# A change to a kernel

A Trainium2 kernel in raw Bass. Each change is traced through the code before it is run; then its result is given, and at the end why.

## The inputs

The reference program's inputs, by name, type and shape:

~~~text
x: float32 [2, 2048, 512]
ctx_2048: float32 [2, 77, 1024]
mask_BxS2_ik0: int32 [2, 77]
L0_attn_Wq: float32 [512, 512]
L0_attn_Wkv_short: float32 [512, 1024]
L0_attn_Wkv_long: float32 [512, 1024]
L0_attn_Wo: float32 [512, 512]
L0_attn_mix_weight: float32 []
L0_attn_decay_factor: float32 []
L0_xattn_b: float32 [1]
L0_ffn_w_gate: float32 [1408, 512]
L0_ffn_w_up: float32 [1408, 512]
L0_ffn_w_down: float32 [512, 1408]
~~~

## The kernel

This version passes the check below. Parts that the changes do not touch are left out, as marked.

~~~python
from contextlib import ExitStack
import concourse.bass as bass
from concourse import mybir
F32 = mybir.dt.float32
F16 = mybir.dt.float16
I32 = mybir.dt.int32
U32 = mybir.dt.uint32
ALU = mybir.AluOpType
ACT = mybir.ActivationFunctionType
AX = mybir.AxisListType
P = 128
B, L, H = 2, 2048, 512
NH, HD = 16, 32
KT = H // P
BANK = 512
EPS = 1e-5
class Rises:
    def __init__(self, sem, per_pass, step=1, credit=0):
        self.sem, self.per_pass, self.step, self.credit = sem, per_pass, step, credit
    def at(self, n, k):
        return n * (self.per_pass * self.step) + (self.credit * self.per_pass + k) * self.step
    def before(self, n, k):
        return self.at(n, k) - self.per_pass * self.step
def wait_apart(eng, rises, value, passed):
    eng.wait_ge(rises.sem, value)
    eng.sem_inc(passed, 1)
def give_credit(pool, counts):
    for s in counts:
        if s.credit:
            pool.sem_inc(s.sem, s.credit * s.per_pass * s.step)
# ... lines 31 to 36 left out
def f16_parts(x):
    dims = " ".join("abcde"[:len(x.shape) - 1])
    return x.bitcast(F16).rearrange(f"{dims} (s f) -> {dims} s f", s=2)
class Quantiser:
# ... lines 41 to 45 left out
    def __call__(self, n, src, dst, width, done):
# ... lines 47 to 50 left out
        wide = lambda ap: ap[:, 0:blocks].unsqueeze(2).to_broadcast([P, blocks, FP4])
        t, m = dst, m[:, 0:width]
        def link(ins):
            ins.then_inc(sig.sem, 1)
            self.k += 1
            dve.wait_ge(sig.sem, sig.at(n, self.k))
        link(nc.vector.tensor_reduce(amax[:, 0:blocks], by16(src), AX.X, ALU.max, apply_absolute_value=True))
        link(nc.vector.tensor_scalar(scale[:, 0:blocks], amax[:, 0:blocks], 1.0 / 6.0, 1e-12, ALU.mult, ALU.max))
        link(nc.vector.reciprocal(inv[:, 0:blocks], scale[:, 0:blocks]))
        link(nc.vector.scalar_tensor_tensor(by16(t), by16(src), SHADE, wide(inv), ALU.mult, ALU.mult))
        link(nc.vector.tensor_scalar(m.bitcast(U32), t.bitcast(U32), EXPONENT, None, ALU.bitwise_and))
        link(nc.vector.tensor_scalar(m, m, 1.0, ROUNDER, ALU.max, ALU.mult))
        link(nc.vector.tensor_tensor(t, t, m, ALU.add))
# ... lines 64 to 70 stand in the diff
        dist_i = sb("dist_int", [P, 2, P], I32)
# ... lines 72 to 80 stand in the diff
            sp.dma_start(gates[:, 0:1], mix_weight.to_broadcast([P, 1])).then_inc(gate_in, 16)
# ... lines 82 to 90 stand in the diff
            nc.gpsimd.iota(dist_i[:, 1, :], pattern=[[-1, P]], base=0, channel_multiplier=1).then_inc(counted, 1)
            nc.gpsimd.iota(pos_i[:, :], pattern=[[1, L // P]], base=0, channel_multiplier=L // P).then_inc(counted, 1)
        @block.scalar
        def _(act):
            act.wait_ge(gate_in, 32)
            nc.scalar.activation(gates[:, 2:3], gates[:, 0:1], ACT.Exp, scale=-1.0).then_inc(gate_exp, 1)
        @block.vector
        def _(dve):
            done = [0]
            def link(ins):
                ins.then_inc(linked, 1)
                done[0] += 1
                dve.wait_ge(linked, done[0])
            dve.wait_ge(gate_exp, 1)
            link(nc.vector.tensor_scalar_add(gates[:, 2:3], gates[:, 2:3], 1.0))
            link(nc.vector.reciprocal(gates[:, 3:4], gates[:, 2:3]))
            link(nc.vector.tensor_scalar(gates[:, 4:5], gates[:, 3:4], -1.0, 1.0, ALU.mult, ALU.add))
            link(nc.vector.tensor_scalar(gates[:, 5:6], gates[:, 1:2], -1.0, 1.0, ALU.mult, ALU.add))
            link(nc.vector.tensor_scalar(gates[:, 6:7], gates[:, 5:6], -2.0, None, ALU.mult))
            dve.wait_ge(counted, 3)
            link(nc.vector.tensor_copy(dist[:, :, :], dist_i[:, :, :]))
            link(nc.vector.tensor_scalar(dist[:, :, :], dist[:, :, :], 0.0, gates[:, 6:7], ALU.max, ALU.mult))
            link(nc.vector.tensor_copy(kinkA[:, :], dist[:, 0, :]))
            link(nc.vector.tensor_copy(kinkB[:, 0, :], dist[:, 1, :]))
            link(nc.vector.tensor_tensor(kinkB[:, 1, :], dist[:, 1, :], kinkB[:, 0, :], ALU.subtract))
            link(nc.vector.tensor_copy(pos[:, 0, :], pos_i[:, :]))
            link(nc.vector.tensor_scalar(pos[:, 0, :], pos[:, 0, :], gates[:, 5:6], None, ALU.mult))
            link(nc.vector.tensor_copy(pos16[:, 0, :], pos[:, 0, :]))
            link(nc.vector.tensor_tensor(pos[:, 1, :], pos[:, 0, :], pos16[:, 0, :], ALU.subtract))
            link(nc.vector.tensor_copy(pos16[:, 1, :], pos[:, 1, :]))
# ... lines 121 to 127 stand in the diff
QKT = 3 * H // P
VT = 2 * TG
JOBS = 3
EXTRA = FT - B * NG
DOWN_TILES = (6, FT - 6)
JOB_WIDE = max(H, max(DOWN_TILES) * P)
JOB_AT = ((0, 3, 6, 9, 12, 14), (0, 3, 7, 12, 14, 16), (0, 3, 7))
JOB_TURNED = ((4, 7, 10, 13, 16, 18), (5, 8, 11, 15, 17, 19), (5, 8, 11))
MEASURE, NORM = 5, 9
UPSCALE = 64.0
PRODUCTS = ((0, 0), (0, 1), (1, 0))
# ... lines 139 to 145 stand in the diff
        xT = sb("xn_T_parts", [P, 2, KT, 2, GROUP], F16)
        w_parts = sb("w_qkv_parts", [P, 2, KT, 5 * H], F16)
        parts = sb("qk_parts", [P, 4, 2, GROUP], F16)
        v_heads = sb("v_heads", [P, 2, NH, TG, HD], F32)
        raw = sb("w_raw", [P, 3, JOB_WIDE], F32)
        quant = sb("w_quant", [P, 3, JOB_WIDE], F32)
        down_T = sb("w_down_T", [P, 2, max(DOWN_TILES), P], F16)
        scratch = [sb("wq_amax", [P, JOB_WIDE // FP4], F32), sb("wq_scale", [P, JOB_WIDE // FP4], F32),
                   sb("wq_inv", [P, JOB_WIDE // FP4], F32), sb("wq_m", [P, JOB_WIDE], F32)]
        ident = sb("ident_p", [P, P], F32)
        stats = sb("stats_p", [P, TG, 6], F32)
        mv = sb("mean_var_p", [P, TG, 2], F32)
        std = sb("std_p", [P, TG], F32)
        rstd = sb("rstd_p", [P, TG], F32)
        eps = sb("eps_p", [P, 1], F32)
        tp = ps("transposed_p", [P, 2, BANK], F32)
# ... lines 162 to 167 stand in the diff
        stat = Rises(sem("p_stat"), TG)
        aggr = Rises(sem("p_aggr"), TG)
        rooted = Rises(sem("p_rooted"), 1)
        inverted = Rises(sem("p_inverted"), 1)
        normed = Rises(sem("p_normed"), TG)
        turned = Rises(sem("p_turned"), KT)
        copied = Rises(sem("p_copied"), KT, credit=1)
        copied_lo = Rises(sem("p_copied_lo"), KT, credit=1)
        w_hi = sem("p_weights_hi")
        w_lo = sem("p_weights_lo")
        product = Rises(sem("p_product"), QKT + VT, credit=1)
        hi_done = Rises(sem("p_hi"), QKT)
        lo_done = Rises(sem("p_lo"), QKT)
# ... lines 181 to 187 stand in the diff
        w_turned = Rises(sem("w_turned"), JOBS, credit=1)
        w_copied = Rises(sem("w_copied"), JOBS)
        w_copied_lo = Rises(sem("w_copied_lo"), JOBS)
        down_stored = Rises(sem("w_down_stored"), 2, 16, credit=1)
        block = ctx.enter_context(nc.Block())
        scale = float(HD) ** -0.5
        def is_last(n):
            return isinstance(n, int) and n == B * NG - 1
        def count_before(n):
            return EXTRA if is_last(n) else 0
        def jobs(n, u, left):
            first = u * DOWN_TILES[0]
            tiles = [(0, n, w_gate, 0, H), (1, n, w_up, 0, H), (2, n // 2, w_down, first, DOWN_TILES[u] * P)]
            if left < 2:
                tiles += [(u, B * NG + i, (w_gate, w_up)[u], 0, H) for i in range(EXTRA)]
            return tiles
        def turned_to(kind, row, width, part):
            if kind == 2:
                return down_T[:, part, 0:width // P, :]
            return f16_parts(wgu[:, :, :, :])[:, 0:KT, kind, part, bass.ds(row * P, P)]
        def over_groups(eng, group):
            with nc.Fori(0, B * NG // 2 - 1, engines=[eng.engine], hint_back_edge=True) as m:
                for u in range(2):
                    group(m * 2 + u, u, 2)
            for u in range(2):
                group(B * NG - 2 + u, u, 1 - u)
        def bank_free(eng, n, j):
            k = j - 4
            if k < 0:
                t, a = divmod(k + VT, 2)
                s = (vs_done, vl_done)[a]
                eng.wait_ge(s.sem, s.before(n, t + 1))
            elif k < QKT:
                eng.wait_ge(lo_done.sem, lo_done.at(n, k + 1))
            else:
                t, a = divmod(k - QKT, 2)
                s = (vs_done, vl_done)[a]
                eng.wait_ge(s.sem, s.at(n, t + 1))
        @block.sync
        def _(sp):
            def load_job(n, u, left, k):
                _, row, src, first, width = jobs(n, u, left)[k]
                if k >= 3 or not isinstance(n, int) or n > 0:
                    sp.wait_ge(quantised.sem, quantised.at(n, count_before(n) + k - 2))
                sp.dma_start(raw[:, k % 3, 0:width], src[bass.ds(row * P, P), first * P:first * P + width])\
                    .then_inc(raw_in[k % 3].sem, 16)
            def after_product(n, u, left, m):
                for k in range(len(jobs(n, u, left))):
                    if m == min(JOB_AT[left][k] + 2, QKT + VT - 1):
                        if k + 3 < len(jobs(n, u, left)):
                            load_job(n, u, left, k + 3)
                        elif left:
                            load_job(n + 1, 1 - u, 2, k % 3)
                    if k == 2 and m == JOB_TURNED[left][k] + 2:
                        sp.wait_ge(w_copied_lo.sem, w_copied_lo.at(n, count_before(n) + 3))
                        first, count = u * DOWN_TILES[0], DOWN_TILES[u]
                        for part in range(2):
                            sp.dma_start(f16_parts(wd_scr)[:, first:first + count, part, bass.ds(n // 2 * P, P)],
# ... lines 246 to 251 stand in the diff
                    sp.dma_start(xg[:, u, :, :], group_of(x, n + 2)).then_inc(loaded[u].sem, 16)
                for m in range(QKT):
                    sp.wait_ge(lo_done.sem, lo_done.at(n, m + 1))
                    sp.dma_start(qk_scr[m // KT, bass.ds(n // NG, 1), (m % KT) * P:(m % KT + 1) * P, :,
                                        bass.ds(n % NG, 1), :].rearrange("o p two u n -> (o p) (two u) n"),
                                 parts[:, m % 4, :, :]).then_inc(stored[m % 4].sem, 16)
                    after_product(n, u, left, m)
                for m in range(QKT, QKT + VT):
                    after_product(n, u, left, m)
                for a, done in ((0, vs_done), (1, vl_done)):
                    sp.wait_ge(done.sem, done.at(n, TG))
                    dst = v_scr[a, bass.ds(n // NG * NH, NH), :, bass.ds(n % NG * TG, TG), :]
# ... lines 264 to 270 stand in the diff
        def _(pool):
            give_credit(pool, [copied, copied_lo, product, vs_done, vl_done, w_turned, down_stored] + stored + v_stored)
            nc.gpsimd.memset(ident[:, :], 0.0).then_inc(ident0, 1)
            pool.wait_ge(ident0, 1)
            nc.gpsimd.affine_select(out=ident[:, :], in_=ident[:, :], compare_op=ALU.not_equal, fill=1.0, base=0,
                                    pattern=[[-1, P]], channel_multiplier=1).then_inc(consts, 1)
            nc.gpsimd.memset(eps[:, :], EPS).then_inc(consts, 1)
        @block.vector
        def _(dve):
            def measure(n, u):
                dve.wait_ge(loaded[u].sem, loaded[u].at(n // 2, 1))
                for t in range(TG):
# ... lines 283 to 303 left out
            def weight_jobs(n, u, left, m):
                for k, (kind, row, _, _, width) in enumerate(jobs(n, u, left)):
                    if m == JOB_TURNED[left][k]:
                        number = count_before(n) + k
                        wait_apart(dve, w_copied, w_copied.at(n, number + 1), passed)
                        nc.vector.scalar_tensor_tensor(
                            turned_to(kind, row, width, 1), wt[:, 0:width].rearrange("p (c q) -> p c q", q=P), UPSCALE,
                            turned_to(kind, row, width, 0), ALU.mult, ALU.subtract).then_inc(w_copied_lo.sem, 1)
                for k, (_, _, _, _, width) in enumerate(jobs(n, u, left)):
# ... lines 313 to 320 left out
            def group(n, u, left):
# ... lines 322 to 333 left out
                for t in range(TG):
                    j = QKT + 2 * t + 1
                    dve.wait_ge(product.sem, product.at(n, j + 1))
                    if t == 0:
                        dve.wait_ge(v_stored[1].sem, v_stored[1].before(n, 1))
# ... lines 339 to 353 left out
        def _(act):
# ... lines 355 to 361 left out
            def weight_jobs(n, u, left, m):
                for k, (kind, row, _, _, width) in enumerate(jobs(n, u, left)):
                    if m == JOB_TURNED[left][k]:
# ... lines 365 to 368 left out
                        nc.scalar.activation(turned_to(kind, row, width, 0), wt[:, 0:width].rearrange("p (c q) -> p c q", q=P),
                                             ACT.Copy, scale=UPSCALE).then_inc(w_copied.sem, 1)
            def group(n, u, left):
                for m in range(QKT):
# ... lines 373 to 375 left out
                    s = stored[m % 4]
# ... lines 377 to 382 left out
                for t in range(TG):
                    j = QKT + 2 * t
                    act.wait_ge(product.sem, product.at(n, j + 1))
                    if t == 0:
                        act.wait_ge(v_stored[0].sem, v_stored[0].before(n, 1))
# ... lines 388 to 397 left out
            act.wait_ge(consts, 2)
# ... lines 399 to 405 left out
        def _(pe):
            pe.wait_ge(consts, 2)
# ... lines 408 to 414 left out
            def weight_jobs(n, u, left, m):
                for k, (_, _, _, _, width) in enumerate(jobs(n, u, left)):
                    if m == JOB_TURNED[left][k]:
                        number = count_before(n) + k
                        pe.wait_ge(quantised.sem, quantised.at(n, number + 1))
                        if number or not isinstance(n, int) or n > 0:
# ... lines 421 to 454 left out
KB = L // P
NQ = L // BANK
CHUNKS = KB * NQ
UNITS = 4
PASSES = B * NH // 2
PBUF = 8
TURN = 7
PARTS3 = 3 * HD
NPOS = 6
MROW = PARTS3 + NPOS
# ... lines 465 to 467 left out
WEIGH = 10
MIX = 11
BY_POOL = (0, 1, 3, 5, 7, 9, 11, 13, 14)
BY_DMA = ((2, 6, 10), (4, 8, 12, 15))
ADDS = len(BY_POOL) - 1
POURS = [len(blocks) for blocks in BY_DMA]
COUNT_POURED = (14, KB + 3)
COUNT_ADDED = KB + 1
TAKE_SUMS = 5
def adds_until(kb):
    return max(1, BY_POOL.index(kb))
def chunks_of(i):
# ... lines 480 to 486 stand in the diff
        ps = lambda name, shape, dt: ctx.enter_context(nc.psum_tensor(name, shape, dt))
        sem = lambda name: ctx.enter_context(nc.semaphore(name))
        q_op = [sb(f"q_operand{w}", [P, L], F16) for w in range(UNITS)]
        q_up = [sb(f"q_operand_above{w}", [P, L], F16) if w % 2 == 0 else None for w in range(UNITS)]
        k_op = [sb(f"k_operand{w}", [P, L], F16) for w in range(UNITS)]
        v_op = sb("v_operand", [P, UNITS, KB, HD], F32)
        ones = sb("ones", [P, HD], F32)
        probs = sb("probs_T", [P, PBUF, L], F32)
        added_sum = sb("probs_added", [P, 2, L], F32)
        poured_sum = [sb(f"probs_poured{i}", [P, L], F32) for i in range(2)]
        rowmax = sb("rowmax_parts", [P, 2, KB, NQ], F32)
        negmax = sb("negmax", [P, 2, KB], F32)
        maxT = sb("negmax_T", [KB, 2, P], F16)
        oT = sb("o_T", [P, 2, BANK], F32)
        sums = sb("sums_T", [P, BANK], F32)
        inv = sb("sums_inverse", [P, BANK], F32)
        o_w = sb("o_weighed", [P, 2, BANK], F32)
        o_mix = sb("o_mixed", [P, 2, BANK], F32)
        ident = sb("ident_f32", [P, P], F32)
        ident16 = sb("ident_f16", [P, P], F16)
        pa = ps("scores_qk", [P, 3, BANK], F32)
        pb = ps("scores_kq", [P, 2, BANK], F32)
        po = ps("outputs_T", [P, BANK], F32)
        pc = ps("sums", [P, BANK], F32)
# ... lines 511 to 517 stand in the diff
        scoredA = Rises(sem("a_scored_qk"), UNITS * CHUNKS)
        maxed = Rises(sem("a_maxed"), UNITS * (CHUNKS + 1), credit=1)
        turned = Rises(sem("a_max_turned"), UNITS)
        roundm = Rises(sem("a_max_rounded"), UNITS)
        scoredB = Rises(sem("a_scored_kq"), UNITS * CHUNKS)
        expd = Rises(sem("a_exp"), UNITS * CHUNKS, credit=1)
        summed = Rises(sem("a_pv"), UNITS * KB, credit=1)
        added = Rises(sem("a_added"), UNITS * ADDS, credit=1)
        poured = [Rises(sem(f"a_poured{i}"), UNITS * POURS[i], 16) for i in range(2)]
        counted = Rises(sem("a_counted"), UNITS, credit=1)
        counted_poured = [Rises(sem(f"a_counted_poured{i}"), UNITS, credit=1) for i in range(2)]
        taken = Rises(sem("a_o_taken"), UNITS, credit=1)
        sums_out = Rises(sem("a_sums_out"), UNITS, credit=1)
        inverted = Rises(sem("a_inverted"), UNITS * NQ)
        weighed = Rises(sem("a_weighed"), UNITS, credit=1)
        mixed = Rises(sem("a_mixed"), 2)
        stored = [Rises(sem(f"a_stored{p}"), NQ, 16, credit=1) for p in range(2)]
        block = ctx.enter_context(nc.Block())
        def after(w, n, last, steps=1):
# ... lines 537 to 542 stand in the diff
                p, a = divmod(w, 2)
                head = n * 2 + p
                def scr(which, part):
                    return qk_scr[which, bass.ds(head // NH, 1), bass.ds(head % NH * HD, HD), part, :, :]\
                        .rearrange("o d u n -> (o d) (u n)")
                s = opened[w].sem
                for dst in (q_op[w], q_up[w]) if a == 0 else (q_op[w],):
                    for r, part in enumerate((0, 0, 1)):
                        sp.dma_start(dst[r * HD:(r + 1) * HD, :], scr(0, part)).then_inc(s, 16)
                for r, part in enumerate((0, 1, 0)):
# ... lines 553 to 558 stand in the diff
                sp.wait_ge(roundm.sem, roundm.at(n, w + 1))
                for dst in (q_op[w], q_up[w]) if w % 2 == 0 else (q_op[w],):
                    sp.dma_start(dst[MROW:MROW + 1, :], maxT[:, w % 2, :]).then_inc(maxrow[w].sem, 16)
            def store(p, n):
                sp.wait_ge(mixed.sem, mixed.at(n, p + 1))
                for qt in range(NQ):
                    dst = attn_scr[bass.ds(n * 2 + p, 1), :, qt * BANK:(qt + 1) * BANK]
# ... lines 566 to 584 stand in the diff
                    if after(w, n, last):
                        place_max(*after(w, n, last))
                    if w == 0 and not first:
                        store(1, n - 1)
                    if w == 2:
                        store(0, n)
                    if not last:
                        sp.wait_ge(scoredB.sem, scoredB.at(n, (w + 1) * CHUNKS))
                        load(w, n + 1)
            one_pass(0, True, False)
            with nc.Fori(0, (PASSES - 2) // TURN, engines=[sp.engine], hint_back_edge=True) as m:
                for i in range(TURN):
                    one_pass(m * TURN + (i + 1), False, False)
            one_pass(PASSES - 1, False, True)
            store(1, PASSES - 1)
            for s in stored:
                sp.wait_ge(s.sem, s.at(PASSES - 1, s.per_pass))
        @block.gpsimd
        def _(pool):
            give_credit(pool, [maxed, expd, summed, added, counted, taken, sums_out, weighed] + counted_poured + stored)
            nc.gpsimd.memset(ones[:, :], 1.0).then_inc(consts, 1)
            nc.gpsimd.memset(ident[:, :], 0.0).then_inc(chain, 1)
            pool.wait_ge(chain, 1)
            nc.gpsimd.affine_select(out=ident[:, :], in_=ident[:, :], compare_op=ALU.not_equal, fill=1.0, base=0,
# ... lines 609 to 614 stand in the diff
                if b == 1:
                    first = probs[:, 0, :]
                    wait_apart(pool, counted, counted.at(n, w - 1), passed)
                else:
                    first = total
                    wait_apart(pool, added, added.at(n, w * ADDS + adds_until(b) - 1), passed)
                nc.gpsimd.tensor_tensor(total, first, probs[:, b % PBUF, :], ALU.add).then_inc(added.sem, 1)
            def pour(w, n, b, c):
                i = BY_DMA[c].index(b)
                wait_apart(pool, expd, expd.at(n, (w * KB + b + 1) * NQ), passed)
                if i == 0:
                    wait_apart(pool, counted_poured[c], counted_poured[c].at(n, w), passed)
                    nc.gpsimd.dma_start(poured_sum[c][:, :], probs[:, b % PBUF, :]).then_inc(poured[c].sem, 16)
# ... lines 628 to 631 left out
            def one_pass(n):
                for w in range(UNITS):
# ... lines 634 to 639 left out
                for i in range(2):
                    one_pass(m * 2 + i)
        @block.scalar
        def _(act):
            def round_max(w, n):
                act.wait_ge(turned.sem, turned.at(n, w + 1))
                if w >= 2:
                    act.wait_ge(maxrow[w - 2].sem, maxrow[w - 2].at(n, maxrow[w - 2].per_pass))
                elif not isinstance(n, int) or n > 0:
                    s = maxrow[w + 2]
                    act.wait_ge(s.sem, s.before(n, s.per_pass))
                nc.scalar.copy(maxT[:, w % 2, :], pt[0:KB, 0:P]).then_inc(roundm.sem, 1)
            def take_sums(w, n):
# ... lines 653 to 658 stand in the diff
                    back = unit_before(w, n, first)
                    for kb in range(KB):
                        if back and kb == TAKE_SUMS:
                            take_sums(*back)
                        if kb == (TURN_MAX + 2) % KB and after(w, n, last):
                            round_max(*after(w, n, last))
                        u, b = divmod(w * KB + kb - PBUF, KB)
                        act.wait_ge(summed.sem, summed.at(n, u * KB + b + 1))
                        if b in BY_POOL:
                            act.wait_ge(added.sem, added.at(n, u * ADDS + adds_until(b)))
                        elif u >= 0 or not first:
                            c = int(b in BY_DMA[1])
                            act.wait_ge(poured[c].sem, poured[c].at(n, u * POURS[c] + BY_DMA[c].index(b) + 1))
                        for qt in range(NQ):
                            k = (w * KB + kb) * NQ + qt
                            act.wait_ge(scoredB.sem, scoredB.at(n, k + 1))
                            nc.scalar.activation(probs[:, kb % PBUF, qt * BANK:(qt + 1) * BANK], pb[:, k % 2, :], ACT.Exp)\
                                .then_inc(expd.sem, 1)
            one_pass(0, True, False)
            with nc.Fori(0, (PASSES - 2) // TURN, engines=[act.engine], hint_back_edge=True) as m:
                for i in range(TURN):
                    one_pass(m * TURN + (i + 1), False, False)
            one_pass(PASSES - 1, False, True)
# ... lines 682 to 690 stand in the diff
                nc.vector.reduce_max(rowmax[:, w % 2, c // NQ, c % NQ:c % NQ + 1], pa[:, k % 3, :], AX.X)\
                    .then_inc(maxed.sem, 1)
            def negate(w, n):
                dve.wait_ge(maxed.sem, maxed.at(n, (w + 1) * (CHUNKS + 1) - 1))
                nc.vector.tensor_reduce(negmax[:, w % 2, :], rowmax[:, w % 2, :, :], AX.X, ALU.max, negate=True)\
                    .then_inc(maxed.sem, 1)
            for c in range(CHUNKS):
                max_chunk(0, 0, c)
            negate(0, 0)
            for c in range(EARLY):
                max_chunk(1, 0, c)
            def take(w, n):
                dve.wait_ge(summed.sem, summed.at(n, (w + 1) * KB))
# ... lines 704 to 712 left out
            def mix(p, n):
                dve.wait_ge(weighed.sem, weighed.at(n, 2 * p + 2))
                dve.wait_ge(stored[p].sem, stored[p].before(n, NQ))
                nc.vector.tensor_tensor(o_mix[:, p, :], o_w[:, 0, :], o_w[:, 1, :], ALU.add).then_inc(mixed.sem, 1)
            def one_pass(n, first, last):
                for w in range(UNITS):
# ... lines 719 to 730 left out
                            if c == CHUNKS - 1:
                                negate(*unit)
                        if back and i == MIX and back[0] % 2:
                            mix(back[0] // 2, back[1])
            one_pass(0, True, False)
            with nc.Fori(0, (PASSES - 2) // TURN, engines=[dve.engine], hint_back_edge=True) as m:
                for i in range(TURN):
                    one_pass(m * TURN + (i + 1), False, False)
            one_pass(PASSES - 1, False, True)
            end = (UNITS - 1, PASSES - 1)
            for r in range(NQ):
                invert(*end, r)
            weigh(*end)
# ... lines 744 to 751 stand in the diff
                r = tile - chunk * NQ
                if r < 0:
                    return [(0, NQ, 1)]
                if r >= NQ:
                    return [(0, NQ, -1)]
                return [x for x in ((0, r, -1), (r, 1, 0), (r + 1, NQ - 1 - r, 1)) if x[1]]
            def scores_for_max(w, n, c):
                t, kc = divmod(c, NQ)
                k = w * CHUNKS + c
                if c == 0:
                    pe.wait_ge(opened[w].sem, opened[w].at(n, opened[w].per_pass))
                if k >= 3:
                    pe.wait_ge(maxed.sem, maxed.at(n, k - 2 + (k - 3) // CHUNKS))
                else:
                    m = max(j for j in range(UNITS * CHUNKS) if j % 3 == k)
                    pe.wait_ge(maxed.sem, maxed.before(n, m + 1 + m // CHUNKS))
                bank = pa[:, k % 3, :]
                if w % 2:
                    last = score(bank, q_op[w][0:PARTS3, t * P:(t + 1) * P],
                                 k_op[w][0:PARTS3, kc * BANK:(kc + 1) * BANK], True, True)
                else:
                    for i, (r, m, side) in enumerate(runs(t, kc)):
                        q = (q_up if side > 0 else q_op)[w]
                        out = bank[:, r * P:(r + m) * P]
                        last = score(out, q[0:MROW, t * P:(t + 1) * P],
                                     k_op[w][0:MROW, kc * BANK + r * P:kc * BANK + (r + m) * P], i == 0, side != 0)
# ... lines 778 to 780 left out
            def turn_max(w, n):
                pe.wait_ge(maxed.sem, maxed.at(n, (w + 1) * (CHUNKS + 1)))
                if w > 0 or not isinstance(n, int) or n > 0:
                    pe.wait_ge(roundm.sem, roundm.at(n, w))
                nc.tensor.transpose(pt[0:KB, 0:P], negmax[:, w % 2, :], ident[:, :]).then_inc(turned.sem, 1)
            def scores_for_exp(w, n, kb, qt):
# ... lines 787 to 790 left out
                k = k_op[w][0:MROW + 1, kb * P:(kb + 1) * P]
                bank = pb[:, number % 2, :]
                if w % 2:
                    last = score(bank, k, q_op[w][0:MROW + 1, qt * BANK:(qt + 1) * BANK], True, True)
                else:
                    for j, (r, m, side) in enumerate(runs(kb, qt)):
                        q = (q_up if side < 0 else q_op)[w]
                        out = bank[:, r * P:(r + m) * P]
                        last = score(out, k, q[0:MROW + 1, qt * BANK + r * P:qt * BANK + (r + m) * P], j == 0, side != 0)
                        if side == 0:
                            for part in range(2):
                                last = score(out, ident16[:, :], kinkB[:, part, :], False, part == 1)
# ... lines 803 to 811 left out
            def count(src, done, first, last):
                for qt in range(NQ):
                    mm = nc.tensor.matmul(pc[qt * HD:(qt + 1) * HD, :], ones[:, :], src[:, qt * BANK:(qt + 1) * BANK],
# ... lines 815 to 818 left out
                    pe.wait_ge(sums_out.sem, sums_out.at(n, w))
                pe.wait_ge(poured[c].sem, poured[c].at(n, (w + 1) * POURS[c]))
                count(poured_sum[c], counted_poured[c], c == 0, c == 1)
            def count_added(w, n):
                pe.wait_ge(added.sem, added.at(n, (w + 1) * ADDS))
                count(added_sum[:, w % 2, :], counted, False, False)
            def counts(w, n, i):
                for c in range(2):
                    if i == COUNT_POURED[c]:
                        count_poured(w, n, c)
                if i == COUNT_ADDED:
                    count_added(w, n)
# ... lines 831 to 836 stand in the diff
                    scores_for_exp(0, 0, *divmod(c - NQ, NQ))
            def one_pass(n, first, last):
                for w in range(UNITS):
                    ahead, back = after(w, n, last), unit_before(w, n, first)
                    def scores(kb, qt):
                        if kb < KB:
                            scores_for_exp(w, n, kb, qt)
                        elif ahead:
                            scores_for_exp(*ahead, kb - KB, qt)
                    for i in range(KB):
                        distance, chunks = chunks_of(i)
                        unit = after(w, n, last, distance)
# ... lines 849 to 870 left out
            end = (UNITS - 1, PASSES - 1)
# ... lines 872 to 880 left out
NT = B * L // P
# ... lines 882 to 902 left out
class Turns:
    def __init__(self, sem, order, kind):
        self.sem, self.values = sem, {}
# ... lines 906 to 909 left out
    def passed(self, eng, k, n):
        if n >= 0:
            eng.wait_ge(self.sem, self.values[k, n])
class Mark:
    def __init__(self, sem, per_tile=1, step=1):
        self.sem, self.per_tile, self.step = sem, per_tile, step
    def passed(self, eng, n, k=None):
        if n >= 0:
            eng.wait_ge(self.sem, (n * self.per_tile + (self.per_tile if k is None else k)) * self.step)
# ... lines 919 to 923 left out
def finish(nc, x, attn_scr, wo, ctx_in, mask, bias, wgu, wd_scr, out):
    with ExitStack() as ctx:
        sb = lambda name, shape, dt: ctx.enter_context(nc.sbuf_tensor(name, shape, dt))
        ps = lambda name, shape, dt: ctx.enter_context(nc.psum_tensor(name, shape, dt))
        sem = lambda name: ctx.enter_context(nc.semaphore(name))
        wo_sb = sb("wo_sb", [P, KT, H], F32)
        wd = sb("w_down", [P, FT, 2, H], F16)
        ident = sb("identity", [P, P], F32)
        ident16 = sb("identity_f16", [P, P], F16)
        ctx_sb = sb("ctx_sb", [CTX, B, CD], F32)
        kx = sb("kx", [P, B, XH // 2, PAIR], F32)
        mask_i = sb("mask_int", [P, B, CTX], I32)
        mask_f = sb("mask_f", [P, B, CTX], F32)
        bias_f = sb("bias_f", [P, 1], F32)
        mask_x = sb("mask_x", [P, B, XH, CTX], F32)
# ... lines 939 to 962 left out
        x16 = sb("x_parts", [P, 2, H], F16)
        xqT = sb("xq_T", [P, 2, KT, 2, P], F16)
# ... lines 965 to 967 left out
        h16 = sb("hidden_parts", [P, 2, FF], F16)
        hT = sb("hidden_T", [P, FT, 2, P], F16)
# ... lines 970 to 976 left out
        ph = ps("f_hidden_T", [P, 4, 2, P], F16)
        px = ps("f_x_T", [P, KT, 2, P], F16)
# ... lines 979 to 1004 left out
        block = ctx.enter_context(nc.Block())
        @block.sync
        def _(sp):
            sp.dma_start(wo_sb[:, :, :], wo.rearrange("(c p) n -> p c n", p=P)).then_inc(weights, 16)
            sp.dma_start(ctx_sb[:, :, :], ctx_in.rearrange("b s d -> s b d")).then_inc(weights, 16)
            sp.dma_start(mask_i[:, :, :].rearrange("p b s -> p (b s)"),
                         mask.rearrange("(o b) s -> o (b s)", o=1).to_broadcast([P, B * CTX])).then_inc(weights, 16)
            sp.dma_start(bias_f[:, :], bias.rearrange("(o b) -> o b", o=1).to_broadcast([P, 1])).then_inc(weights, 16)
# ... lines 1013 to 1032 left out
        def _(pool):
# ... lines 1034 to 1042 left out
            wide = lambda ap: ap.unsqueeze(2).to_broadcast([P, H // FP4, FP4])
# ... lines 1044 to 1075 left out
        def _(act):
            act.wait_ge(ready, 3)
            for b in range(B):
# ... lines 1079 to 1088 left out
            def normalise(n, i, src):
                shifted[i].passed(act, n)
                nc.scalar.activation(ln[i][:, :], src, ACT.Identity, bias=shift[i][:, 0:1], scale=rstd[i][:, 0:1])\
                    .then_inc(normed[i].sem, 1)
            def slot(kind, n):
# ... lines 1094 to 1117 left out
                elif kind == "copy probs":
                    x_product.passed(act, n - 1)
                    for i, src in enumerate((pt[0:CTX, :], pl[0:CTX, 1, :])):
                        p_turned.passed(act, n, i + 1)
                        nc.scalar.copy(pT[:, i * 4:(i + 1) * 4, :], src.rearrange("p (c q) -> p c q", q=P))\
# ... lines 1123 to 1152 left out
        def _(dve):
            def link(ins, k):
                ins.then_inc(mask_link, 1)
                dve.wait_ge(mask_link, k)
            dve.wait_ge(weights, 64)
            link(nc.vector.tensor_copy(mask_f[:, :, :], mask_i[:, :, :]), 1)
            link(nc.vector.tensor_scalar(mask_f[:, :, :], mask_f[:, :, :], -1.0, 1.0, ALU.mult, ALU.add), 2)
            link(nc.vector.tensor_scalar(mask_f[:, :, :], mask_f[:, :, :], MASKED, bias_f[:, 0:1], ALU.mult, ALU.add), 3)
            for b in range(B):
                link(nc.vector.tensor_copy(mask_x[:, b, :, :], mask_f[:, b, :].unsqueeze(1).to_broadcast([P, XH, CTX])), 4 + b)
            quant_h = [Quantiser(nc, dve, links[i], scratch) for i in range(2)]
            def measure(n, i, src):
                nc.vector.bn_stats(stats[i][:, :], src).then_inc(stat[i].sem, 1)
# ... lines 1166 to 1174 left out
            def slot(kind, n):
# ... lines 1176 to 1183 left out
                elif kind == "softmax":
# ... lines 1185 to 1194 left out
                    nc.vector.tensor_tensor(lg[:, :, :], lg[:, :, :], lmax[:, :].unsqueeze(2).to_broadcast([P, XH, CTX]),
# ... lines 1196 to 1201 left out
                elif kind == "scale cross":
# ... lines 1203 to 1205 left out
                    nc.vector.tensor_tensor(xo[:, :].rearrange("p (h d) -> p h d", d=XD),
                                            pl[:, 0, :].rearrange("p (h d) -> p h d", d=XD),
                                            linv[:, :].unsqueeze(2).to_broadcast([P, XH, XD]), ALU.mult)\
# ... lines 1209 to 1253 left out
        def _(pe):
            pe.wait_ge(weights, 64)
            pe.wait_ge(ready, 3)
            for b in range(B):
# ... lines 1258 to 1262 left out
            def slot(kind, n):
# ... lines 1264 to 1283 left out
                elif kind == "turn probs":
                    exped.passed(pe, n)
                    q_copied.passed(pe, n)
                    for i, dst in enumerate((pt[0:CTX, :], pl[0:CTX, 1, :])):
                        for j in range(4):
                            last = nc.tensor.transpose(dst[:, j * P:(j + 1) * P], lg[:, i * 4 + j, :], ident[:, :])
# ... lines 1290 to 1296 left out
                elif kind == "turn x":
                    x_lo.passed(pe, n)
                    xq_copied.passed(pe, n - 1)
                    for c in range(KT):
                        for part in range(2):
                            last = nc.tensor.transpose(px[:, c, part, :], x16[:, part, c * P:(c + 1) * P], ident16[:, :])
                    last.then_inc(xq_turned.sem, 1)
                elif kind[:7] == "turn h ":
# ... lines 1305 to 1311 left out
                    for j in range(m):
                        for part in range(2):
                            last = nc.tensor.transpose(ph[:, j, part, :], h16[:, part, (c + j) * P:(c + j + 1) * P], ident16[:, :])
# ... lines 1315 to 1346 left out
def kernel(**inputs):
# ... lines 1348 to 1358 left out
    out = nc.dram_tensor("out", (B * L // P, P, H), F32, kind="ExternalOutput").ap()
    qk_scr = nc.dram_tensor("qk_parts_dram", (3, B, H, 2, NG, GROUP), F16, kind="Internal").ap()
    pos_scr = nc.dram_tensor("positions_dram", (8, L), F16, kind="Internal").ap()
    attn_scr = nc.dram_tensor("attention_dram", (B, H, L), F32, kind="Internal").ap()
    x = aps["x"]
    v_scr = nc.dram_tensor("v_dram", (2, B * NH, P, KB, HD), F32, kind="Internal").ap()
# ... lines 1365 to 1367 left out
    with (nc.sbuf_tensor("w_gate_up", [P, KT, 2, FF], F32) as wgu, nc.sbuf_tensor("gates", [P, 8], F32) as gates,
          nc.sbuf_tensor("kink_qk", [P, P], F16) as kinkA, nc.sbuf_tensor("kink_kq", [P, 2, P], F16) as kinkB):
        with ExitStack() as ctx:
            w = ctx.enter_context(nc.sbuf_tensor("w_qkv", [P, KT, 5 * H], F32))
            xg = ctx.enter_context(nc.sbuf_tensor("x_groups", [P, 2, TG, H], F32))
            weights = [ctx.enter_context(nc.semaphore(f"p_weights{i}")) for i in range(5)]
            x_in = [ctx.enter_context(nc.semaphore(f"p_loaded{u}")) for u in range(2)]
            sources = ((aps["L0_attn_Wq"], 0), (wkv_s, 0), (wkv_l, 0), (wkv_s, H), (wkv_l, H))
            loads = [(w[:, :, i * H:(i + 1) * H], src[:, c0:c0 + H].rearrange("(c p) n -> p c n", p=P), weights[i])
                     for i, (src, c0) in enumerate(sources)]
            groups = [(xg[:, u, :, :], group_of(x_groups, u), x_in[u]) for u in range(2)]
            prepare(nc, aps["L0_attn_mix_weight"], aps["L0_attn_decay_factor"], gates, kinkA, kinkB, pos_scr,
# ... lines 1380 to 1382 left out
        attend(nc, qk_scr, v_scr, gates, kinkA, kinkB, pos_scr, attn_scr.rearrange("b (h d) n -> (b h) d n", d=HD))
# ... lines 1384 to 1386 left out
    return r.results[0]["out"].reshape(B, L, H)
~~~

## The check

Each version is built for the chip and then run in the instruction-level simulator with its race detector on. The run must end, and the outputs must be finite and agree with the reference within bounds. A version can fail by a data race, a semaphore race, a deadlock, NaN or inf, wrong values, a read of memory that it has not written, or a refusal by the build. The simulator fills memory that was never written with NaN and refuses most reads of bytes that still belong to an earlier tile. The race detector takes semaphore waits and drains, with what follows from them, as order. Queue order serves between TensorE's matmuls and transposes, except in the row-tile case below; on another engine it does not order a compute instruction's write after an earlier compute instruction's read, whatever the distance. It also counts as data races, when nothing orders them, two engines on one PSUM bank and 32-partition quadrant, reads included; two matmuls from different row tiles of one tiling mode into one bank and quadrant; and two Pool instructions in which different Q7 cores both read or both write the same 16 partitions, the cores being counted from each operand's start partition. A wait on an engine's compute instruction covers its earlier compute instructions. Most reads of SBUF or PSUM bytes last written under another tensor's name are refused, padding included.

## Change 1, to the kernel above

~~~diff
--- before.py
+++ after.py
@@ -64,7 +64,11 @@
         link(nc.vector.tensor_tensor(t, t, m, ALU.subtract))
         last = nc.vector.tensor_tensor(by16(dst), by16(t), wide(scale), ALU.mult)
         last.then_inc(done.sem, 1)
+PENDING = {}
 def prepare(nc, mix_weight, decay_factor, gates, kinkA, kinkB, pos_scr, first_loads):
+    kept = ExitStack()
+    pos16 = kept.enter_context(nc.sbuf_tensor("pos_parts", [P, 8, L // P], F16))
+    PENDING["positions"] = kept, pos16, pos_scr
     with ExitStack() as ctx:
         sb = lambda name, shape, dt: ctx.enter_context(nc.sbuf_tensor(name, shape, dt))
         sem = lambda name: ctx.enter_context(nc.semaphore(name))
@@ -72,9 +76,8 @@
         dist = sb("dist", [P, 2, P], F32)
         pos_i = sb("pos_int", [P, L // P], I32)
         pos = sb("pos", [P, 2, L // P], F32)
-        pos16 = sb("pos_parts", [P, 8, L // P], F16)
         gate_in, gate_exp, counted = sem("c_gate_in"), sem("c_gate_exp"), sem("c_counted")
-        linked, parts_done, stored = sem("c_linked"), sem("c_parts_done"), sem("c_stored")
+        linked = sem("c_linked")
         block = ctx.enter_context(nc.Block())
         @block.sync
         def _(sp):
@@ -82,9 +85,6 @@
             sp.dma_start(gates[:, 1:2], decay_factor.to_broadcast([P, 1])).then_inc(gate_in, 16)
             for dst, src, done in first_loads:
                 sp.dma_start(dst, src).then_inc(done, 16)
-            sp.wait_ge(parts_done, 1)
-            sp.dma_start(pos_scr.rearrange("r (p i) -> p r i", p=P), pos16[:, :, :]).then_inc(stored, 16)
-            sp.wait_ge(stored, 16)
         @block.gpsimd
         def _(pool):
             nc.gpsimd.iota(dist_i[:, 0, :], pattern=[[1, P]], base=0, channel_multiplier=-1).then_inc(counted, 1)
@@ -121,7 +121,7 @@
             link(nc.vector.tensor_tensor(pos16[:, 2, :], pos[:, 1, :], pos16[:, 1, :], ALU.subtract))
             link(nc.vector.tensor_scalar(pos16[:, 3:6, :], pos16[:, 0:3, :], -1.0, None, ALU.mult))
             link(nc.vector.memset(pos16[:, 6, :], 1.0))
-            nc.vector.memset(pos16[:, 7, :], -1.0).then_inc(parts_done, 1)
+            link(nc.vector.memset(pos16[:, 7, :], -1.0))
 GROUP = 512
 NG = L // GROUP
 TG = GROUP // P
@@ -139,7 +139,8 @@
 def group_of(x, n):
     return x[bass.ds(n, 1), :, :].rearrange("o (t p) d -> p (o t) d", p=P)
 def project(nc, x, w, weights, xg, x_in, qk_scr, v_scr, w_gate, w_up, w_down, wgu, wd_scr):
-    with ExitStack() as ctx:
+    kept, pos16, pos_scr = PENDING["positions"]
+    with kept, ExitStack() as ctx:
         sb = lambda name, shape, dt: ctx.enter_context(nc.sbuf_tensor(name, shape, dt))
         ps = lambda name, shape, dt: ctx.enter_context(nc.psum_tensor(name, shape, dt))
         sem = lambda name: ctx.enter_context(nc.semaphore(name))
@@ -162,6 +163,7 @@
         mm = ps("products_p", [P, 4, BANK], F32)
         wt = ps("w_turned_p", [P, 2 * BANK], F32)
         consts = sem("p_consts")
+        pos_stored = sem("p_positions_stored")
         ident0 = sem("p_ident0")
         passed = sem("p_passed")
         loaded = [Rises(s, 1, 16) for s in x_in]
@@ -181,7 +183,8 @@
         vs_done = Rises(sem("p_vs"), TG, credit=1)
         vl_done = Rises(sem("p_vl"), TG, credit=1)
         stored = [Rises(sem(f"p_stored{i}"), QKT // 4, 16, credit=1) for i in range(4)]
-        v_stored = [Rises(sem(f"p_v_stored{i}"), 1, 16, credit=1) for i in range(2)]
+        v_stored = [Rises(nc.alloc_semaphore(f"p_v_stored{i}"), 1, 16, credit=1) for i in range(2)]
+        PENDING["v stored"] = v_stored
         raw_in = [Rises(sem(f"w_loaded{i}"), 1, 16) for i in range(3)]
         links = Rises(sem("w_linked"), JOBS * (Quantiser.steps - 1))
         quantised = Rises(sem("w_quantised"), JOBS)
@@ -246,6 +249,7 @@
                                          down_T[:, part, 0:count, :]).then_inc(down_stored.sem, 16)
             for k in range(3):
                 load_job(0, 0, 2, k)
+            sp.dma_start(pos_scr.rearrange("r (p i) -> p r i", p=P), pos16[:, :, :]).then_inc(pos_stored, 16)
             def group(n, u, left):
                 if left > 1:
                     sp.wait_ge(turned.sem, turned.at(n, KT))
@@ -264,7 +268,8 @@
                     sp.dma_start(dst.rearrange("h p k d -> p h (k d)"),
                                  v_heads[:, a, :, :, :].rearrange("p h k d -> p h (k d)")).then_inc(v_stored[a].sem, 16)
             over_groups(sp, group)
-            for s in stored + v_stored:
+            sp.wait_ge(pos_stored, 16)
+            for s in stored:
                 sp.wait_ge(s.sem, s.at(B * NG - 1, s.per_pass))
             sp.wait_ge(down_stored.sem, down_stored.at(B * NG - 1, 2))
         @block.gpsimd
@@ -480,7 +485,6 @@
     k = (i - ASTEPS) % KB * NQ
     return (1 if i < ASTEPS else 2), list(range(k, k + NQ))
 EARLY = (KB - ASTEPS) * NQ
-ROW_LOADS = UNITS + 6 * UNITS // 2
 def attend(nc, qk_scr, v_scr, gates, kinkA, kinkB, pos_scr, attn_scr):
     with ExitStack() as ctx:
         sb = lambda name, shape, dt: ctx.enter_context(nc.sbuf_tensor(name, shape, dt))
@@ -511,7 +515,9 @@
         pt = ps("turned", [P, BANK], F32)
         consts = sem("a_consts")
         chain = sem("a_const_chain")
-        rows = sem("a_rows")
+        rows = [sem(f"a_rows{i}") for i in range(2)]
+        zeroed = sem("a_zeroed")
+        v_written = PENDING["v stored"]
         passed = sem("a_passed")
         opened = [Rises(sem(f"a_opened{w}"), 10 - 3 * (w % 2), 16) for w in range(UNITS)]
         maxrow = [Rises(sem(f"a_maxrow{w}"), 2 - w % 2, 16) for w in range(UNITS)]
@@ -537,6 +543,16 @@
             return (w + steps, n) if w + steps < UNITS else None if last else (w + steps - UNITS, n + 1)
         def unit_before(w, n, first):
             return (w - 1, n) if w > 0 else None if first else (UNITS - 1, n - 1)
+        def load_positions(eng, w):
+            one, minus_one = (pos_scr[r:r + 1, :].to_broadcast([3, L]) for r in (6, 7))
+            for dst, src in ((k_op[w], (one, pos_scr[0:3, :], pos_scr[6:7, :])), (q_op[w], (pos_scr[3:6, :], one)),
+                             (q_up[w], (pos_scr[0:3, :], minus_one))):
+                for third, part in enumerate(src):
+                    row = PARTS3 + 3 * third
+                    eng.dma_start(dst[row:min(row + 3, MROW + third // 2), :], part).then_inc(rows[w // 2], 16)
+        def v_was_written(eng):
+            for s in v_written:
+                eng.wait_ge(s.sem, s.at(B * NG - 1, 1))
         @block.sync
         def _(sp):
             def load(w, n):
@@ -553,6 +569,8 @@
                     sp.dma_start(k_op[w][r * HD:(r + 1) * HD, :], scr(1 + a, part)).then_inc(s, 16)
                 if not isinstance(n, int) or n > 0:
                     sp.wait_ge(summed.sem, summed.before(n, (w + 1) * KB))
+                if w == 0 and isinstance(n, int) and n == 0:
+                    v_was_written(sp)
                 sp.dma_start(v_op[:, w, :, :], v_scr[a, bass.ds(head, 1), :, :, :].rearrange("o p k d -> p (o k) d"))\
                     .then_inc(s, 16)
             def place_max(w, n):
@@ -566,19 +584,13 @@
                     sp.dma_start(dst.rearrange("o d q -> (o d) q"), o_mix[qt * HD:(qt + 1) * HD, p, :])\
                         .then_inc(stored[p].sem, 16)
             load(0, 0)
-            for w in (0, 2):
-                one, minus_one = (pos_scr[r:r + 1, :].to_broadcast([3, L]) for r in (6, 7))
-                for dst, src in ((k_op[w], (one, pos_scr[0:3, :], pos_scr[6:7, :])), (q_op[w], (pos_scr[3:6, :], one)),
-                                 (q_up[w], (pos_scr[0:3, :], minus_one))):
-                    for third, part in enumerate(src):
-                        row = PARTS3 + 3 * third
-                        sp.dma_start(dst[row:min(row + 3, MROW + third // 2), :], part).then_inc(rows, 16)
-            sp.wait_ge(consts, 4)
+            load_positions(sp, 2)
+            sp.wait_ge(zeroed, 4)
             for w in (1, 3):
-                sp.dma_start(k_op[w][MROW:MROW + 1, :], pos_scr[6:7, :]).then_inc(rows, 16)
+                sp.dma_start(k_op[w][MROW:MROW + 1, :], pos_scr[6:7, :]).then_inc(rows[1], 16)
             for w in range(1, UNITS):
                 load(w, 0)
-            sp.wait_ge(rows, 16 * ROW_LOADS)
+            sp.wait_ge(rows[1], 16 * (7 + 2))
             place_max(0, 0)
             def one_pass(n, first, last):
                 for w in range(UNITS):
@@ -609,6 +621,11 @@
                                     pattern=[[-1, P]], channel_multiplier=1).then_inc(chain, 1)
             pool.wait_ge(chain, 2)
             nc.gpsimd.tensor_copy(ident16[:, :], ident[:, :]).then_inc(consts, 1)
+            pool.wait_ge(consts, 2)
+            for i, operand in enumerate((q_op[1], k_op[1], q_op[3], k_op[3])):
+                nc.gpsimd.memset(operand[PARTS3:P, :], 0.0).then_inc(zeroed, 1)
+                pool.wait_ge(zeroed, i + 1)
+            v_was_written(pool)
             def add(w, n, b):
                 total = added_sum[:, w % 2, :]
                 wait_apart(pool, expd, expd.at(n, (w * KB + b + 1) * NQ), passed)
@@ -653,6 +670,7 @@
                 act.wait_ge(counted_poured[1].sem, counted_poured[1].at(n, w + 1))
                 act.wait_ge(weighed.sem, weighed.at(n, w))
                 nc.scalar.copy(sums[:, :], pc[:, :]).then_inc(sums_out.sem, 1)
+            load_positions(act, 0)
             round_max(0, 0)
             def one_pass(n, first, last):
                 for w in range(UNITS):
@@ -682,9 +700,6 @@
             take_sums(UNITS - 1, PASSES - 1)
         @block.vector
         def _(dve):
-            for w in (1, 3):
-                nc.vector.memset(q_op[w][PARTS3:P, :], 0.0)
-                nc.vector.memset(k_op[w][PARTS3:P, :], 0.0).then_inc(consts, 1)
             def max_chunk(w, n, c):
                 k = w * CHUNKS + c
                 dve.wait_ge(scoredA.sem, scoredA.at(n, k + 1))
@@ -744,8 +759,8 @@
             mix(1, PASSES - 1)
         @block.tensor
         def _(pe):
-            pe.wait_ge(consts, 4)
-            pe.wait_ge(rows, 16 * ROW_LOADS)
+            pe.wait_ge(consts, 2)
+            pe.wait_ge(rows[0], 16 * 7)
             def score(out, lhsT, rhs, start, stop):
                 return nc.tensor.matmul(out, lhsT, rhs, start=start, stop=stop, skip_group_check=True)
             def runs(tile, chunk):
@@ -831,6 +846,7 @@
             for c in range(CHUNKS):
                 scores_for_max(0, 0, c)
             turn_max(0, 0)
+            pe.wait_ge(rows[1], 16 * (7 + 2))
             for c in range(EARLY):
                 scores_for_max(1, 0, c)
                 if NQ <= c < NQ + 6:
~~~

### Trace

1. Hunks in order.
- `prepare`: `pos16` moves to a `kept` stack, allocated first, and is handed on through `PENDING`.
- `parts_done` and `stored` removed.
- SP's store of `pos16` to `pos_scr` removed with both its waits.
- The last DVE memset becomes `link(...)`.
- `project` opens `with kept, ExitStack()`, so `pos16` is freed at its end.
- New semaphore `pos_stored`.
- `v_stored` comes from `nc.alloc_semaphore` and is handed to `attend`.
- SP stores `pos16` after the first three `load_job` calls.
- SP's tail waits on `pos_stored` and no longer on `v_stored`.
- `ROW_LOADS` removed.
- `rows` becomes two semaphores; `zeroed` and `v_written` added.
- New helpers `load_positions` and `v_was_written`.
- `load(0, 0)` waits for `v_was_written` before its `v_op` DMA.
- SP loads positions for unit 2 only, waits `zeroed >= 4`, then `rows[1] >= 144`.
- Pool zeroes rows `PARTS3:P` of four operands, then calls `v_was_written`.
- ACT calls `load_positions(act, 0)`.
- The DVE memsets are removed.
- PE opens with `consts >= 2` and `rows[0] >= 112`.
- PE waits `rows[1] >= 144` before unit 1.

2. Is the `pos16` store ordered after DVE's writes? Every write is linked, the last included, so DVE has seen all of them complete before `prepare`'s block ends. SP's DMA in `project` has no wait of its own. Its order is the block boundary, the same one that carries `kinkA`, `kinkB` and `gates` to later phases. `sp.wait_ge(pos_stored, 16)` holds SP until `pos_scr` has landed, before `pos16` is freed and before `attend` reads it. `pos16` is opened after `w` and `xg` and closed before them, so the nesting holds.

3. Row counts. For `k_op[w]`, thirds 0, 1, 2 give rows 96:99, 99:102 and 102:min(105, 103), so three DMAs. `q_op` and `q_up` take two each, rows 96:99 and 99:102. That is 7 DMAs, 112 on `rows[0]`, all issued by ACT, matching PE's `16 * 7`. `rows[1]` gets 7 + 2 DMAs, 144, matching both waits. The old `ROW_LOADS` was 4 + 12 = 16 = 14 + 2, which agrees. Each wait is for the full count, so no partial sum can meet it.

4. `consts` in `attend`. Pool increments it at the `ones` memset and at the `ident16` copy, giving 2. The two DVE increments are gone. PE and Pool wait for 2, and no printed wait for 4 remains. `pool.wait_ge(consts, 2)` puts the `ident16` copy before the memsets.

5. The Pool memsets. They are SBUF writes of F16 on partitions 96:128, legal for GpSimd. Each is followed by `pool.wait_ge(zeroed, i + 1)`, so no two Pool writes overlap. SP's write of row 102 in `k_op[1]` and `k_op[3]` follows `zeroed >= 4`. `place_max` for units 1 and 3 comes later on SP, behind the same wait. PE reads rows 0:103 of the odd operands only after `rows[1] >= 144`, whose last DMAs were issued after `zeroed >= 4`. The zeroing is covered.

6. Unit 0 without SP's wait on `rows[0]`. `place_max(0, 0)` writes row 102 of `q_op[0]` and `q_up[0]`. ACT's DMAs write rows 96:102 there, which are disjoint. `place_max` also waits on `roundm`, which follows `turned`, which follows PE's `rows[0]` wait. ACT issues its DMAs before `round_max(0, 0)`, so no cycle forms.

7. The read of `v_scr`. `B * NG - 1` = 7, and `at(7, 1)` = 7·16 + (1 + 1)·16 = 144. The credit is 16 and eight stores add 128, so 144 is the full count. SP waits for both semaphores before the first `v_op` load, and all later loads follow on SP. The DRAM side is closed by `v_was_written(sp)`.

8. The SBUF side. The last two stores, n = 7, read `v_heads[:, a, :, :, :]`, and nobody in `project` now waits for them. In-loop waits use `before(n, 1)`, which reaches 128 at n = 7. `pos_stored` counts a DMA issued at the start. `stored` and `down_stored` count DMAs issued earlier than the v stores: the down store goes out at m = 11 + 2 = 13 for `left` = 0. The Trainium skill, "DMA: Bandwidth & Descriptors", says completion is not in issue order and that only the full count shows a DMA has finished. The two reads can therefore be in flight when `v_heads` is freed.

9. Where `v_heads` lies, in bytes per partition, assuming stack allocation from the end of the persistent tensors. `w` is 4·2560·4 = 40960 and `xg` is 2·4·512·4 = 16384, ending at 57344. `pos16` adds 256, giving 57600. Lines 143 to 145 print no tensor. `xT` is 2·4·2·512·2 = 16384, ending at 73984. `w_parts` is 40960, ending at 114944. `parts` is 8192, ending at 123136. `v_heads` is 2·16·4·32·4 = 16384, so it spans 123136 to 139520.

10. What `attend` places there, if `w` and `xg` are freed first; lines 1380 to 1382 are left out. The ten operands `q_op` (4), `q_up` (2) and `k_op` (4) take 4096 each, ending at 40960. `v_op` is 4·16·32·4 = 8192, ending at 49152. `ones` adds 128, giving 49280. `probs` is 65536, ending at 114816. `added_sum` is 16384, ending at 131200. `poured_sum[0]` ends at 139392 and `poured_sum[1]` at 147584. So `v_heads` falls under `added_sum` slot 1 and both `poured_sum` tiles.

11. Who writes those bytes first? `added_sum` is written by Pool's `add`, and `poured_sum` by Pool's `pour` DMA. Both come after `v_was_written(pool)`. PE's reads follow `added` and `poured`. The early unordered writers are the q and k loads, the position loads and the Pool memsets below 49280. `ident` and `ident16` lie beyond `rowmax` and the output tiles, well above 147584. None of them touches 123136 to 139520.

12. Does a different base change this? If `w` and `xg` stayed allocated, `v_heads` would sit at 65792 to 82176 of `attend`'s region, inside `probs`. ACT's first exp follows `scoredB`, which needs unit 0's `opened` count of 10 DMAs. That count includes the `v_op` load issued after `v_was_written(sp)`. `scores_for_max` waits on it at c = 0, so that layout is ordered as well.

13. The semaphore across blocks. `alloc_semaphore` keeps `v_stored` out of the stack, so no `attend` semaphore reuses it while increments still arrive. `PENDING` is refilled on each build. What a block exit does with outstanding DMAs is not in the printed lines.

14. The removed DVE memsets carried no waits. DVE now starts at `max_chunk`, behind `scoredA`.

15. Weighing. No printed line shows a fault. The riskiest new accesses are the last `v_heads` reads running into `attend`, whose reused bytes are first written behind `v_was_written(pool)`. The DRAM read is closed by `v_was_written(sp)`. The remaining risk is the allocation layout and the block exit. The forecast is a pass.

Verdict before the run: it passes the check (chance of passing: 70 in 100).

### Result

The version passed the check. It also gave the right result on a Trainium2 chip.

## Why change 1 passed

A near version read memory that it had not written, or went out of bounds:

~~~text
RuntimeError: Attempt to read data for sbuf tensor pos_parts_kept (id: 17) accessed memory that's potentially conflicting with
  - pos_parts (line 71, 
~~~

From that version to this one:

~~~diff
--- before.py
+++ after.py
@@ -67,9 +67,10 @@
 PENDING = {}
 def prepare(nc, mix_weight, decay_factor, gates, kinkA, kinkB, pos_scr, first_loads):
-    PENDING["positions"] = pos_scr
+    kept = ExitStack()
+    pos16 = kept.enter_context(nc.sbuf_tensor("pos_parts", [P, 8, L // P], F16))
+    PENDING["positions"] = kept, pos16, pos_scr
     with ExitStack() as ctx:
         sb = lambda name, shape, dt: ctx.enter_context(nc.sbuf_tensor(name, shape, dt))
         sem = lambda name: ctx.enter_context(nc.semaphore(name))
-        pos16 = sb("pos_parts", [P, 8, L // P], F16)
         dist_i = sb("dist_int", [P, 2, P], I32)
         dist = sb("dist", [P, 2, P], F32)
@@ -139,9 +140,9 @@
     return x[bass.ds(n, 1), :, :].rearrange("o (t p) d -> p (o t) d", p=P)
 def project(nc, x, w, weights, xg, x_in, qk_scr, v_scr, w_gate, w_up, w_down, wgu, wd_scr):
-    with ExitStack() as ctx:
+    kept, pos16, pos_scr = PENDING["positions"]
+    with kept, ExitStack() as ctx:
         sb = lambda name, shape, dt: ctx.enter_context(nc.sbuf_tensor(name, shape, dt))
         ps = lambda name, shape, dt: ctx.enter_context(nc.psum_tensor(name, shape, dt))
         sem = lambda name: ctx.enter_context(nc.semaphore(name))
-        pos16 = sb("pos_parts_kept", [P, 8, L // P], F16)
         xT = sb("xn_T_parts", [P, 2, KT, 2, GROUP], F16)
         w_parts = sb("w_qkv_parts", [P, 2, KT, 5 * H], F16)
@@ -249,6 +250,5 @@
             for k in range(3):
                 load_job(0, 0, 2, k)
-            pos_rows = PENDING["positions"]
-            sp.dma_start(pos_rows.rearrange("r (p i) -> p r i", p=P), pos16[:, :, :]).then_inc(pos_stored, 16)
+            sp.dma_start(pos_scr.rearrange("r (p i) -> p r i", p=P), pos16[:, :, :]).then_inc(pos_stored, 16)
             def group(n, u, left):
                 if left > 1:
@@ -586,5 +586,5 @@
             load(0, 0)
             load_positions(sp, 2)
-            sp.wait_ge(zeroed, 2)
+            sp.wait_ge(zeroed, 4)
             for w in (1, 3):
                 sp.dma_start(k_op[w][MROW:MROW + 1, :], pos_scr[6:7, :]).then_inc(rows[1], 16)
@@ -622,7 +622,8 @@
             pool.wait_ge(chain, 2)
             nc.gpsimd.tensor_copy(ident16[:, :], ident[:, :]).then_inc(consts, 1)
-            for w in (1, 3):
-                nc.gpsimd.memset(q_op[w][PARTS3:P, :], 0.0)
-                nc.gpsimd.memset(k_op[w][PARTS3:P, :], 0.0).then_inc(zeroed, 1)
+            pool.wait_ge(consts, 2)
+            for i, operand in enumerate((q_op[1], k_op[1], q_op[3], k_op[3])):
+                nc.gpsimd.memset(operand[PARTS3:P, :], 0.0).then_inc(zeroed, 1)
+                pool.wait_ge(zeroed, i + 1)
             v_was_written(pool)
             def add(w, n, b):
~~~

The fragile spot is the delayed store of the position rows. DVE writes `pos16` in `prepare`, but the DMA `sp.dma_start(pos_scr.rearrange(...), pos16[:, :, :]).then_inc(pos_stored, 16)` now runs in `project`. The check's rule decides it: most reads of SBUF or PSUM bytes last written under another tensor's name are refused.

The near version allocated `pos_parts` inside `prepare`'s own stack, which freed it at the end of that phase. `project` then allocated a new tensor, `pos_parts_kept`, as its first tile and stored from it, relying on the same address. No instruction writes under that name, so the store read bytes last written as `pos_parts`. The message names exactly this pair: a read of `pos_parts_kept` conflicting with `pos_parts`.

Here one tensor spans both phases. `kept.enter_context(nc.sbuf_tensor("pos_parts", ...))` keeps it open past `prepare`, `PENDING["positions"]` passes the same handle on, and `with kept, ExitStack() as ctx:` frees it only when `project` ends, behind `sp.wait_ge(pos_stored, 16)`.

Another risk is the last two `v_heads` stores, which `project` no longer waits for. `v_was_written(sp)` and `v_was_written(pool)` wait for the full 144 before the `v_scr` read and before Pool's adds and pours. The simulator found no race there, and the chip run gave the right result.

The trace in hindsight. Step 2 decided it: `pos16` stays open across both phases and is freed behind `pos_stored`. It did not name the same-name rule that the near version broke. Step 7's 144 closed the `v_scr` read.

Step 8 is slightly false: for `left` = 0 `JOB_TURNED` gives 10 for the down job, so its store goes out at m = 10 + 2 = 12, not 13; that is still before the v stores, and the conclusion stands.

Steps 9 to 12 rested on a guessed stack layout and on left-out lines. Step 2's block-boundary order and step 13's block exit rested on unprinted builder behaviour. The pass settles these doubts for the check.

To carry over. When a read moves into a later phase, check that it uses the very tensor handle that was written, and that this allocation stays open until the read's completion wait or that the reused bytes are first written behind such a wait; most SBUF or PSUM reads through a new tensor that is placed at the same address and not itself written are refused by the check.
